# A change to a kernel

A Trainium2 kernel in raw Bass. Each change is traced through the code before it is run; then its result is given, and at the end why.

## The inputs

From the reference program:

~~~python
kernel_name = 'mk_vit_tower_postln_d1_tok_img768_r4_d856a1'
~~~

The reference program's inputs, by name, type and shape:

~~~text
x: float32 [16, 3, 96, 96]
L0_tok_pl_w: float32 [192, 3, 16, 16]
L0_tok_pl_b: float32 [192]
L0_tok_pl_dw: float32 [192, 1, 3, 3]
L0_tok_pl_pw: float32 [192, 192, 1, 1]
L0_tok_pl_pwb: float32 [192]
L0_tok_pg_w1: float32 [192, 768, 1, 1]
L0_tok_pg_b1: float32 [192]
L0_tok_pg_dw: float32 [192, 1, 3, 3]
L0_tok_pg_pw: float32 [192, 192, 1, 1]
L0_tok_pg_pwb: float32 [192]
L0_tok_pg_w2: float32 [192, 192, 1, 1]
L0_tok_pg_b2: float32 [192]
L0_tok_alpha: float32 [1, 192, 1, 1]
L0_tok_f1_dw: float32 [192, 1, 3, 3]
L0_tok_f1_pw: float32 [192, 192, 1, 1]
L0_tok_f1_pwb: float32 [192]
L0_tok_f2_dw: float32 [192, 1, 3, 3]
L0_tok_f2_pw: float32 [192, 192, 1, 1]
L0_tok_f2_pwb: float32 [192]
L0_tok_f3_dw: float32 [192, 1, 3, 3]
L0_tok_f3_pw: float32 [192, 192, 1, 1]
L0_tok_f3_pwb: float32 [192]
L0_tok_ln_g: float32 [192]
L0_tok_ln_b: float32 [192]
L0_tok_cls: float32 [1, 1, 192]
L0_attn_proj_w: float32 [192, 192]
L0_attn_proj_b: float32 [192]
L0_ffn_v_w: float32 [192]
L0_ffn_v_b: float32 []
L0_ffn_gate_w: float32 [192, 8]
L0_ffn_gate_b: float32 [8]
L0_ffn_w1: float32 [8, 192, 768]
L0_ffn_b1: float32 [8, 768]
L0_ffn_w2: float32 [8, 768, 192]
L0_ffn_b2: float32 [8, 192]
L0_ffn_out_w: float32 [2, 192]
L0_ffn_out_b: float32 [192]
L0_ffn_bk_scale: float32 [192]
~~~

## The kernel

This version passes the check below. Parts that the changes do not touch are left out, as marked.

~~~python
from contextlib import ExitStack
import numpy as np
import concourse.bass as bass
from concourse import mybir
F32 = mybir.dt.float32
F32R = mybir.dt.float32r
I32 = mybir.dt.int32
ALU = mybir.AluOpType
ACT = mybir.ActivationFunctionType
AX = mybir.AxisListType
P = 128
B, CIN, PATCH, G = 16, 3, 16, 6
NPX = G * G * B
HPX = NPX // 2
HB = B // 2
D = 192
DB = D - P
KP = CIN * PATCH * PATCH
KT = KP // P
TOK = NPX + B
NT = -(-TOK // P)
LAST = NPX - (NT - 1) * P
SEQ = G * G + 1
E, F = 8, 768
FK = F // P
EPS = 1e-5
K1 = NPX + 1
XW = 2 * P
S = (2 * K1 + E * (P - 1)) // P
NEAR = 2
SPEC = 64 + E + 1
CEN, LGT = D + 1, 2 * D + 1
TW = LGT + E + 1
PE_TAPS = [(-1, 0), (-1, -1), (-1, 1)]
PE_HELPS = [(0, 1), (1, 0), (1, 1), (2, 0), (2, 1)]
TAPS = [(0, 0)] + [(dy, dx) for dy in (-1, 0, 1) for dx in (-1, 0, 1) if (dy, dx) != (0, 0)]
V = {}
# ... lines 38 to 42 left out
NVEC = _n
R_TRI, R_ONE, R_THR, R_IOTA, R_VALID = 0, 2 * P, 3 * P, 3 * P + E * E * NT, 3 * P + E * E * NT + S * (E - 1)
R_HOME, R_SPARE = R_VALID + NT * E, R_VALID + NT * E + 2 * NT
R_COL, R_OFF = R_SPARE + S, R_SPARE + S + NEAR * P
R_POW = R_OFF + NT
NROUTE = R_POW + S
def tower(nc, x, vec, rows, had, w1t, plw, pw, projw, cls, ident, layout, route, w1, b1, w2, b2, outw, xd, yd, out):
    with ExitStack() as ctx:
        def sb(name, shape, dt=F32):
            return ctx.enter_context(nc.sbuf_tensor(name, shape, dt))
        def sem(name):
            return ctx.enter_context(nc.semaphore(name))
        ps = ctx.enter_context(nc.psum_tensor("ps", [P, 8, 512], F32))
# ... lines 56 to 77 left out
        diag_s = sb("diag_s", [P, 18 * P])
        diag = diag_s[:].rearrange("p (f t m k) -> p f t m k", f=3, t=2, m=3)
        zt = w1t_s[:].rearrange("p k c -> p (k c)")[:, 0:NT * D].rearrange("p (t d) -> p t d", t=NT)
        sent = sb("sent", [P, 2, NT, XW])
# ... lines 82 to 98 left out
        zero = sb("zero", [P, XW])
# ... lines 100 to 104 left out
        rk = sb("rk", [P, NT, E])
        sc = sb("sc", [P, 4, NT])
        comb = sb("comb", [P, NT, E])
        combp = sb("combp", [P, NT, SPEC])
        tri = sb("tri", [P, 3, P], F32R)
        pick = sb("pick", [P, NT, E])
# ... lines 111 to 113 left out
        slot = sb("slot", [P, NT, E])
        slot_sum = sb("slot_sum", [P, NT])
        slots = sb("slots", [P, 2, NT], I32)
        tile_cmp = sb("tile_cmp", [1, S, E - 1])
        tile_f = sb("tile_f", [1, S])
        tile_e = sb("tile_e", [1, 2], I32)
        word_f = sb("word_f", [1, 2])
        slot_f = sb("slot_f", [P, 2, NT])
        part = sb("part", [P, 2, NT, E])
        wslot = sb("wslot", [P, 2, NT])
        home_f = sb("home_f", [P, S])
        home = sb("home", [P, S], I32)
        warm = sb("warm", [P, 1])
        vt = sb("vt", [P, NT, P // HB])
        w1_s = sb("w1_s", [P, E, 2, F])
        w1_flat = w1_s[:].rearrange("p e t f -> p (e t f)")
        w2_s = sb("w2_s", [P, E, FK, D])
        w2_flat = w2_s[:].rearrange("p e k d -> p (e k d)")
        xg = arena[:, 0:S * XW].rearrange("p (i c) -> p i c", i=S)
        oh = arena[:, S * XW:S * XW + NEAR * NT * P].rearrange("p (i t s) -> p i t s", i=NEAR, t=NT)
        convf = conv[:].rearrange("p a t c -> p (a t c)")
        hT = convf[:, 0:2 * F].rearrange("p (r f) -> p r f", r=2)
        w1_cur = convf[:, 2 * F + 2 * XW:6 * F + 2 * XW].rearrange("p (r f) -> p r f", r=2)
        xs = convf[:, 2 * F:2 * F + 2 * XW].rearrange("p (r c) -> p r c", r=2)
        yg = diag_s[:, 0:NT * 2 * D].rearrange("p (t w d) -> p t w d", t=NT, w=2)
        vseq = sb("vseq", [64, SEQ])
        ar = sb("ar", [64, SEQ, 2])
        tr = sb("tr", [64, SEQ + 2, 2])
        sw = sb("sw", [64, 2, 2])
        phi = sb("phi", [B, SEQ, 2])
        zz = sb("zz", [B, 6, SEQ])
# ... lines 145 to 149 left out
        d_id = sem("ld_id")
        d_had, d_vec, d_plw, d_pw, d_misc, d_proj, d_ffn, d_cls, d_rows, d_route, d_w1, d_w2 = [
            sem("ld_" + n) for n in ("had", "vec", "plw", "pw", "misc", "proj", "ffn", "cls", "rows", "route", "w1", "w2")]
        d_x = [sem(f"ld_x{k}") for k in range(4)]
        d_clear = sem("slots_cleared")
        d_sent = sem("rows_sent")
        d_xg = [sem(f"ld_slots{k}") for k in range(5)]
        d_yd = sem("y_stored")
        d_yg = [sem(f"ld_y{t}") for t in range(NT)]
        d_out = sem("stored")
        diag_rdy = sem("diag_rdy")
        mid_tap = sem("mid_tap")
        tap_mm = sem("tap_mm")
# ... lines 163 to 172 left out
        v_done = sem("v_done")
        a_done = sem("a_done")
        p_done = sem("p_done")
# ... lines 176 to 196 left out
        home_rdy = sem("home_rdy")
# ... lines 198 to 204 left out
        slots_rdy = sem("slots_rdy")
        tile_e_rdy = sem("tile_e_rdy")
        comb_rdy = sem("comb_rdy")
# ... lines 208 to 219 left out
        y_rdy = sem("y_rdy")
# ... lines 221 to 225 left out
        def vcol(name, i=0, rows=slice(0, P)):
            return vecs[rows, V[name] + i:V[name] + i + 1]
        A, LO, HI = slice(0, P), slice(0, DB), slice(DB, P)
# ... lines 229 to 242 left out
        xg_ps = ps[:, 4, 0:XW]
        y_ps = (ps[:, 5, 0:D], ps[:, 6, 0:D])
        spec_ps = [ps[:, b, o:o + D] for b, o in ((7, 0), (7, D), (4, 0), (4, D), (0, 0))]
        pieces = ((NEAR, NEAR + 1), (NEAR + 1, NEAR + 2), (NEAR + 2, 8), (8, S))
        def load_y(queue, t):
            w = min(P, K1 - t * P)
            row = 1 + 2 * t * P
            queue.dma_start(yg[0:w, t, :, :],
                            yd[row:row + 2 * w, :].rearrange("(p c) d -> p c d", c=2)).then_inc(d_yg[t], 16)
        block = ctx.enter_context(nc.Block())
        @block.sync
        def _(sp):
            sp.dma_start(had_s[:], had).then_inc(d_had, 16)
            sp.dma_start(embed[:, :, 0:D], plw).then_inc(d_plw, 16)
            for g in range(2):
                for kh in range(2):
                    ks = slice(kh * KT // 2, (kh + 1) * KT // 2)
                    sp.dma_start(x_s[:, ks, g * HPX:(g + 1) * HPX], x[g, :, ks, :]).then_inc(d_x[2 * g + kh], 16)
            sp.dma_start(pw_s[:], pw).then_inc(d_pw, 16)
            sp.dma_start(layout_s[:], layout).then_inc(d_misc, 16)
            sp.dma_start(route_s[:], route).then_inc(d_route, 16)
            sp.wait_ge(w1_zero, 1)
            for e in range(E):
                sp.dma_start(w1_s[:, e, 0, :], w1[e, 0:P, :]).then_inc(d_w1, 16)
                sp.dma_start(w1_s[LO, e, 1, :], w1[e, P:D, :]).then_inc(d_w1, 16)
                sp.dma_start(w2_s[:, e, :, :], w2[e]).then_inc(d_w2, 16)
            sp.dma_start(w1_s[DB:DB + 1, :, 1, :], b1).then_inc(d_w1, 16)
            sp.wait_ge(zeroed, 1)
            sp.dma_start(xd.rearrange("(i p) c -> p i c", p=P),
                         zero[:].unsqueeze(1).to_broadcast([P, S, XW])).then_inc(d_clear, 16)
            sp.wait_ge(d_sent, 16 * 2 * NT)
            for k, (a, b) in enumerate(pieces):
                sp.dma_start(xg[:, a:b, :], xd[a * P:b * P, :].rearrange("(i p) c -> p i c", p=P)).then_inc(d_xg[k], 16)
            sp.dma_start(xg[:, 0:NEAR, D:XW],
                         xd[0:NEAR * P, D:XW].rearrange("(i p) c -> p i c", p=P)).then_inc(d_xg[len(pieces)], 16)
            sp.wait_ge(d_yd, 16 * S)
            for t in (0, 2, NT - 1):
                load_y(nc.sync, t)
            for t in (0, 2, NT - 1):
                sp.wait_ge(fin_rdy, t + 1)
                w = min(P, TOK - P * t)
                sp.dma_start(out[t * P:t * P + w, :], zt[0:w, t, :]).then_inc(d_out, 16)
            sp.wait_ge(d_out, 16 * NT)
        def spectral(pool):
            n = 4
            pool.wait_ge(vseq_rdy, 2)
            for i in range(SEQ):
                nc.gpsimd.tensor_tensor(sw[:, 0, :], tr[:, i, :], tr[:, i + 1, :], ALU.add).then_inc(p_done, 1)
                nc.gpsimd.tensor_tensor(sw[:, 1, :], ar[:, i, :], tr[:, i + 1, ::-1], ALU.mult).then_inc(p_done, 1)
                n += 2
                pool.wait_ge(p_done, n)
                nc.gpsimd.tensor_tensor(tr[:, i + 2, :], sw[:, 0, :], sw[:, 1, :], ALU.add).then_inc(p_done, 1)
                n += 1
                pool.wait_ge(p_done, n)
            def link(ins):
                nonlocal n
                ins.then_inc(p_done, 1)
                n += 1
                pool.wait_ge(p_done, n)
            link(nc.gpsimd.tensor_scalar(wi[:, 0:2], tr[0:B, SEQ + 1, :], 2.0 ** -60, None, ALU.mult))
            link(nc.gpsimd.tensor_tensor(wi[:, 2:4], wi[:, 0:2], wi[:, 0:2], ALU.mult))
            link(nc.gpsimd.tensor_tensor(wi[:, 4:5], wi[:, 2:3], wi[:, 3:4], ALU.add))
            link(nc.gpsimd.tensor_tensor(wi[:, 5:6], wi[:, 4:5], neghalf[0:B, NT:NT + 1], ALU.pow))
            link(nc.gpsimd.tensor_copy(phi[:], tr[32:32 + B, SEQ:0:-1, :]))
            th = tr[0:B, 1:SEQ + 1, :]
            link(nc.gpsimd.tensor_tensor(zz[:, 0, :], th[:, :, 0], phi[:, :, 0], ALU.mult))
            link(nc.gpsimd.tensor_tensor(zz[:, 1, :], th[:, :, 1], phi[:, :, 1], ALU.mult))
            link(nc.gpsimd.tensor_tensor(zz[:, 2, :], th[:, :, 0], phi[:, :, 1], ALU.mult))
            link(nc.gpsimd.tensor_tensor(zz[:, 3, :], th[:, :, 1], phi[:, :, 0], ALU.mult))
            link(nc.gpsimd.tensor_tensor(zz[:, 0, :], zz[:, 0, :], zz[:, 1, :], ALU.subtract))
            link(nc.gpsimd.tensor_tensor(zz[:, 1, :], zz[:, 2, :], zz[:, 3, :], ALU.add))
            link(nc.gpsimd.tensor_scalar(wi[:, 6:8], wi[:, 0:2], wi[:, 5:6], 2.0 ** -60, ALU.mult, ALU.mult))
            link(nc.gpsimd.tensor_scalar(zz[:, 2, :], zz[:, 0, :], wi[:, 6:7], None, ALU.mult))
            link(nc.gpsimd.tensor_scalar(zz[:, 3, :], zz[:, 1, :], wi[:, 7:8], None, ALU.mult))
            link(nc.gpsimd.tensor_scalar(zz[:, 4, :], zz[:, 1, :], wi[:, 6:7], None, ALU.mult))
            link(nc.gpsimd.tensor_scalar(zz[:, 5, :], zz[:, 0, :], wi[:, 7:8], None, ALU.mult))
            link(nc.gpsimd.tensor_tensor(ft[:, 0, :], zz[:, 5, :], zz[:, 4, :], ALU.subtract))
            link(nc.gpsimd.tensor_tensor(ft[:, 1, :], zz[:, 2, :], zz[:, 3, :], ALU.add))
            pool.wait_ge(combt_rdy, 1)
            link(nc.gpsimd.tensor_scalar(ft[:], ft[:], 10.0, -10.0, ALU.min, ALU.max))
            for f in range(2):
                r = slice(32 * f, 32 * f + B)
                mask = id_s[0:B, 0:B]
                for g in range(2):
                    nc.gpsimd.tensor_tensor(
                        gm[r, g * HPX:(g + 1) * HPX].rearrange("p (n b) -> p n b", b=HB),
                        ft[:, f, 1:SEQ].unsqueeze(2).to_broadcast([B, SEQ - 1, HB]),
                        mask[:, g * HB:(g + 1) * HB].unsqueeze(1).to_broadcast([B, SEQ - 1, HB]),
                        ALU.mult).then_inc(bk_rdy, 1)
                nc.gpsimd.tensor_tensor(gm[r, NPX:TOK], ft[:, f, 0:1].to_broadcast([B, B]), mask,
                                        ALU.mult).then_inc(bk_rdy, 1)
        @block.gpsimd
        def _(pool):
# ... lines 336 to 373 left out
            def inverse_root(k, grp):
                ts = (slice(0, 2), slice(2, NT))[grp]
                pool.wait_ge(var_rdy, k + 1)
                nc.gpsimd.tensor_tensor(rstd[:, ts], var[:, ts], neghalf[:, ts], ALU.pow).then_inc(rstd_rdy, 1)
# ... lines 378 to 390 left out
            pool.wait_ge(base_rdy, 3)
            nc.gpsimd.tensor_scalar(base[:], base[:], bsum[:, 0:1], None, ALU.subtract).then_inc(base_rdy, 1)
            pool.wait_ge(base_rdy, 4)
            nc.gpsimd.tensor_scalar(shared[:, :], shared[:, :], bsum[:, 1:2], None, ALU.subtract).then_inc(base_rdy, 1)
            pool.wait_ge(base_rdy, 5)
            for k, (c, ts, done) in enumerate(((0, slice(0, 2), 2), (1, slice(0, 2), 4), (0, slice(2, NT), 7),
                                               (1, slice(2, NT), 10))):
                if k:
                    pool.wait_ge(root_rdy, k)
                pool.wait_ge(sq_rdy, done)
                nc.gpsimd.tensor_tensor(root[:, c, ts], sq[:, c, ts], neghalf[:, ts], ALU.pow).then_inc(root_rdy, 1)
            pool.wait_ge(d_clear, 16)
            pool.wait_ge(padded, 11)
            pool.wait_ge(copied, 2 * NT)
            pool.wait_ge(slots_rdy, 2)
            for t in range(NT):
                w = min(P, K1 - t * P)
                for c in range(2):
                    nc.gpsimd.indirect_dma_start(
                        out=xd, out_offset=bass.IndirectOffsetOnAxis(ap=slots[0:w, c, t:t + 1], axis=0),
                        in_=sent[0:w, c, t, :], in_offset=None).then_inc(d_sent, 16)
            pool.wait_ge(d_sent, 16 * 2 * NT)
            spectral(pool)
            pool.wait_ge(home_rdy, 1)
            for i in range(S):
                pool.wait_ge(y_rdy, i + 1)
                nc.gpsimd.indirect_dma_start(
                    out=yd, out_offset=bass.IndirectOffsetOnAxis(ap=home[:, i:i + 1], axis=0),
                    in_=xg[:, i, 0:D], in_offset=None).then_inc(d_yd, 16)
            pool.wait_ge(d_yd, 16 * S)
            inverse_root(0, 0)
            inverse_root(1, 1)
        @block.scalar
        def _(act):
            act.dma_start(w1t_s[:], w1t).then_inc(d_had, 16)
# ... lines 426 to 428 left out
            act.dma_start(projb_s[:], projw[0:1, 2 * D:3 * D]).then_inc(d_proj, 16)
            act.dma_start(cls_s[LAST:LAST + B, :], cls.to_broadcast([B, D])).then_inc(d_cls, 16)
            act.dma_start(rowb[:], rows[0:1, 0:2 * D + E].to_broadcast([P, 2 * D + E])).then_inc(d_rows, 16)
            act.wait_ge(ow_zero, 2)
            bk_row = rows[0:1, 2 * D + E:3 * D + E]
            for f in range(2):
                act.dma_start(ow[32 * f:32 * f + B, :], outw[f:f + 1, :].to_broadcast([B, D])).then_inc(d_ffn, 16)
                act.dma_start(bkr[32 * f:32 * f + B, :], bk_row.to_broadcast([B, D])).then_inc(d_ffn, 16)
            act.dma_start(ow[64:64 + E, :], b2).then_inc(d_ffn, 16)
            act.dma_start(ow[SPEC - 1:SPEC, :], rows[0:1, 3 * D + E:4 * D + E]).then_inc(d_ffn, 16)
# ... lines 439 to 447 left out
            def px(g):
                return slice(g * HPX, (g + 1) * HPX)
            def embed_out(g):
                for t in range(3):
                    act.wait_ge(emb_mm, 3 * g + t + 1)
                    nc.scalar.activation(act_a[:, t, px(g)], ps[:, 4 * g + t, 0:HPX], ACT.Gelu,
                                         bias=vcol("bias1", t)).then_inc(gelu1, 1)
                    act.wait_ge(gelu1, 3 * g + t + 1)
                    middle_tap(g, t, A, V["dw1"])
            def middle_tap(g, t, rows_, taps):
                nc.scalar.activation(act_b[rows_, t, px(g)], act_a[rows_, t, px(g)], ACT.Identity,
                                     scale=vecs[rows_, taps + 9 * t + 4:taps + 9 * t + 5]).then_inc(mid_tap, 1)
            def evacuate(n, bank, dst, rows_, func, bias, scale=1.0):
                act.wait_ge(pw_mm, n)
                nc.scalar.activation(dst, ps[rows_, bank, 0:HPX], func, bias=bias, scale=scale).then_inc(pw_ev, 1)
            def branches(g):
                b, n = 4 * g, 6 * g
                evacuate(n + 1, b + 2, loc[:, 2, px(g)], A, ACT.Gelu, vcol("bias2", 2))
                evacuate(n + 2, b + 1, loc[HI, 1, px(g)], HI, ACT.Gelu, vcol("bias2", 1, HI))
                evacuate(n + 3, b, loc[:, 0, px(g)], A, ACT.Identity, vcol("bias2", 0))
                evacuate(n + 4, b + 1, loc[LO, 1, px(g)], LO, ACT.Identity, vcol("bias2", 1, LO))
                if g == 0:
                    act.wait_ge(gates, 1)
                evacuate(n + 5, b + 2, glob[:, 0, px(g)], A, ACT.Identity, gate[:, 6:7], gate[:, 2:3])
                evacuate(n + 6, b + 3, glob[LO, 1, px(g)], LO, ACT.Identity, gate[LO, 7:8], gate[LO, 3:4])
            def fusion(f, g):
                n, b = 12 + 4 * f + 2 * g, 4 * g
                fn = ACT.Relu if f < 2 else ACT.Identity
                evacuate(n + 1, b, act_a[:, 0, px(g)], A, fn, vcol("fb", 2 * f))
                evacuate(n + 2, b + 1, act_a[LO, 1, px(g)], LO, fn, vcol("fb", 2 * f + 1, LO))
                if f == 0:
                    act.wait_ge(pw_ev, n + 2)
                    for t, rows_ in ((0, A), (1, LO)):
                        middle_tap(g, t, rows_, V["dwf"] + 18)
# ... lines 482 to 506 left out
            def square(c, t, src, rows_):
                nc.scalar.activation(sq_out[rows_, c, t, :], src, ACT.Square, scale=scale,
                                     accum_out=sq[rows_, c, t:t + 1]).then_inc(sq_rdy, 1)
# ... lines 510 to 521 left out
            act.wait_ge(lg_max, 1)
            nc.scalar.activation(comb[:], lg[:], ACT.Exp).then_inc(lg_exp, 1)
            act.wait_ge(zeroed, 1)
            nc.scalar.activation(warm[:], zero[:, 0:1], ACT.Gelu_apprx_tanh)
            def take_rows(i):
                act.wait_ge(xg_mm, i + 1)
                if i >= 2:
                    act.wait_ge(p1_mm, i - 1)
                nc.scalar.copy(xs[:, i % 2, :], xg_ps).then_inc(xs_rdy, 1)
            def first_gelu(i):
                act.wait_ge(p1_mm, i + 1)
                if i >= 2:
                    act.wait_ge(p2_mm, i - 1)
                nc.scalar.activation(hT[:, i % 2, :], p1_ps[i % 2], ACT.Gelu_apprx_tanh).then_inc(hT_rdy, 1)
            take_rows(0)
            for i in range(S):
                if i + 1 == NEAR:
                    first_gelu(i)
                if i + 1 < S:
                    take_rows(i + 1)
                if i + 1 != NEAR:
                    first_gelu(i)
            act.wait_ge(d_yd, 16 * S)
            row = 1 + 2 * (K1 - 1)
            act.dma_start(yg[LAST + 1:LAST + B, NT - 1, :, :].rearrange("p c d -> p (c d)"),
                          yd[row:row + 2, :].rearrange("(o c) d -> o (c d)", o=1).to_broadcast([B - 1, 2 * D])
                          ).then_inc(d_yg[NT - 1], 16)
            for t in (1, 3):
                load_y(nc.scalar, t)
            for t in (1, 3):
                act.wait_ge(fin_rdy, t + 1)
                act.dma_start(out[t * P:(t + 1) * P, :], zt[:, t, :]).then_inc(d_out, 16)
        @block.vector
        def _(dve):
            n = 0
            def own(ins):
                nonlocal n
                n += 1
                ins.then_inc(v_done, 1)
                return n
            def link(ins):
                dve.wait_ge(v_done, own(ins))
            nc.vector.memset(zero[:], 0.0).then_inc(zeroed, 1)
            nc.vector.memset(ones[:], 1.0).then_inc(zeroed, 1)
            nc.vector.memset(unit[:], 0.0).then_inc(unit_rdy, 1)
# ... lines 567 to 577 left out
                def rect(buf, g, t, rows_, dy, dx, sy, sx):
                    y0, y1, x0, x1 = max(0, -dy), G - max(0, dy), max(0, -dx), G - max(0, dx)
                    v = buf[rows_, t, g * HPX:(g + 1) * HPX].rearrange("p (y x) -> p y x", y=G)
                    return v[:, y0 + sy:y1 + sy, (x0 + sx) * HB:(x1 + sx) * HB]
# ... lines 582 to 653 left out
            def norm_stats(src, tiles):
                for t, rows_ in tiles:
                    own(nc.vector.bn_stats(stats[rows_, t, :], src(t, rows_)))
                dve.wait_ge(v_done, n)
                for t, rows_ in tiles:
                    own(nc.vector.bn_aggr(mv[rows_, t, :], stats[rows_, t, :]))
                dve.wait_ge(v_done, n)
                ts = slice(tiles[0][0], tiles[-1][0] + 1)
                nc.vector.tensor_scalar(var[:, ts], mv[:, ts, 1], EPS, None, ALU.add).then_inc(var_rdy, 1)
# ... lines 663 to 671 left out
            def per_token(c):
                return root[:, c, :].unsqueeze(2).to_broadcast([P, NT, E + 1])
# ... lines 674 to 683 left out
            nc.vector.tensor_tensor(vt[:], lgv[:, :, E:E + 1].to_broadcast([P, NT, P // HB]),
                                    blk_s.unsqueeze(1).to_broadcast([P, NT, P // HB]), ALU.mult).then_inc(vt_rdy, 1)
            dve.wait_ge(v_done, n)
            cand = lg[:].unsqueeze(2).to_broadcast([P, NT, E, E])
            for e in range(E):
# ... lines 689 to 694 left out
            own(nc.vector.tensor_reduce(sc[:, 0, :], lg[:], AX.X, ALU.max))
            dve.wait_ge(v_done, n)
            link(nc.vector.tensor_reduce(rk[:], lgt[:], AX.X, ALU.add))
            dve.wait_ge(d_route, 16)
            nc.vector.scalar_tensor_tensor(out=pickr[:], in0=rk[:], scalar=1.5,
                                           in1=route_s[:, R_VALID:R_VALID + NT * E].rearrange("p (t e) -> p t e", t=NT),
                                           op0=ALU.is_lt, op1=ALU.mult).then_inc(pick_rdy, 1)
            own(nc.vector.tensor_scalar(pick[:], rk[:], 1.5, None, ALU.is_lt))
            nc.vector.tensor_tensor(lg[:], lg[:], sc[:, 0, :].unsqueeze(2).to_broadcast([P, NT, E]),
                                    ALU.subtract).then_inc(lg_max, 1)
            dve.wait_ge(lg_exp, 1)
            link(nc.vector.tensor_tensor(comb[:], pick[:], comb[:], ALU.mult))
            link(nc.vector.tensor_reduce(sc[:, 1, :], comb[:], AX.X, ALU.add))
            link(nc.vector.reciprocal(sc[:, 2, :], sc[:, 1, :]))
            link(nc.vector.tensor_tensor(comb[:], comb[:], sc[:, 2, :].unsqueeze(2).to_broadcast([P, NT, E]), ALU.mult))
            dve.wait_ge(padded, 11)
            nc.vector.tensor_copy(combp[:, :, 64:64 + E], comb[:]).then_inc(comb_rdy, 1)
            dve.wait_ge(rank_mm, 1)
            link(nc.vector.tensor_tensor(
# ... lines 714 to 719 left out
            link(nc.vector.tensor_tensor(slot[:], slot[:], pick[:], ALU.mult))
            nc.vector.tensor_reduce(slots[:, 0, :], slot[:], AX.X, ALU.max).then_inc(slots_rdy, 1)
            link(nc.vector.tensor_reduce(slot_sum[:], slot[:], AX.X, ALU.add))
            dve.wait_ge(slots_rdy, 1)
            nc.vector.tensor_tensor(slots[:, 1, :], slot_sum[:], slots[:, 0, :], ALU.subtract).then_inc(slots_rdy, 1)
            dve.wait_ge(slots_rdy, 2)
            link(nc.vector.tensor_tensor(slot_f[:], slots[:], route_s[:, R_OFF:R_OFF + NT].unsqueeze(1).to_broadcast(
                [P, 2, NT]), ALU.add))
# ... lines 728 to 741 left out
            def stage_w1(i):
                expert = words[i // (S // 2)] >> (3 * (i % (S // 2))) & (E - 1)
                if i >= 2:
                    dve.wait_ge(p1_mm, i - 1)
                nc.vector.tensor_copy(w1_cur[:, i % 2, :],
                                      w1_flat[:, bass.ds(expert * (2 * F), 2 * F)]).then_inc(w1_cur_rdy, 1)
            stage_w1(0)
            for i in range(1, NEAR):
                for t in range(NT):
                    own(nc.vector.tensor_scalar(oh[:, i, t, :], column[i], slot_f[:, 1, t:t + 1], None, ALU.is_equal))
                dve.wait_ge(v_done, n)
                for t in range(NT):
                    nc.vector.scalar_tensor_tensor(out=oh[:, i, t, :], in0=column[i], scalar=slot_f[:, 0, t:t + 1],
                                                   in1=oh[:, i, t, :], op0=ALU.is_equal,
                                                   op1=ALU.add).then_inc(near_rdy, 1)
                stage_w1(i)
            dve.wait_ge(slots_rdy, 2)
            for c in range(2):
                link(nc.vector.tensor_tensor(part[:, c, :, :], slot[:],
                                             slots[:, c, :].unsqueeze(2).to_broadcast([P, NT, E]), ALU.is_equal))
                link(nc.vector.tensor_tensor(part[:, c, :, :], part[:, c, :, :], comb[:], ALU.mult))
                own(nc.vector.tensor_reduce(wslot[:, c, :], part[:, c, :, :], AX.X, ALU.add))
            dve.wait_ge(d_ffn, 16 * 7)
            nc.vector.tensor_tensor(ow[:], ow[:], bkr[:], ALU.mult).then_inc(ow_rdy, 1)
            dve.wait_ge(v_mm, 1)
            for r, order in ((slice(0, 32), slice(None)), (slice(32, 64), slice(None, None, -1))):
                own(nc.vector.tensor_scalar(vseq[r, order], v_ps[r, :], vcol("v_b", 0, r), 3.0, ALU.add, ALU.min))
            dve.wait_ge(v_done, n)
            link(nc.vector.tensor_scalar(vseq[:], vseq[:], -3.0, -2.0, ALU.max, ALU.add))
            nc.vector.tensor_copy(ar[:, :, 1], vseq[:]).then_inc(vseq_rdy, 1)
            nc.vector.tensor_scalar(ar[:, :, 0], vseq[:], -1.0, None, ALU.mult).then_inc(vseq_rdy, 1)
            dve.wait_ge(combt_mm, 1)
            nc.vector.tensor_copy(gm[:], combt_ps[:, 0:TOK]).then_inc(combt_rdy, 1)
            link(nc.vector.memset(zt[HI, NT - 1, :], 0.0))
            for i in range(S):
                if i == NEAR:
                    for k in range(len(pieces) + 1):
                        dve.wait_ge(d_xg[k], 16)
                    link(nc.vector.scalar_tensor_tensor(
                        out=home_f[:], in0=xg[:, :, D + 1], scalar=0.0, in1=route_s[:, R_SPARE:R_SPARE + S],
                        op0=ALU.is_equal, op1=ALU.mult))
                    nc.vector.tensor_tensor(home[:], home_f[:], xg[:, :, D + 1], ALU.add).then_inc(home_rdy, 1)
                if i + 2 < S:
                    stage_w1(i + 2)
                dve.wait_ge(p2_mm, i + 1)
                nc.vector.tensor_copy(xg[:, i, 0:D], y_ps[i % 2]).then_inc(y_rdy, 1)
            def zt_src(t, r):
                return zt[r, t, :]
            q = NT - 1
            token_rows = full[:q] + [(q, slice(0, TOK - q * P))]
            def combine(tiles):
                for t, r in tiles:
                    dve.wait_ge(d_yg[t], 16 if t < q else 32)
                    for c in range(2):
                        dve.wait_ge(v_done, n)
                        own(nc.vector.scalar_tensor_tensor(out=zt[r, t, :], in0=yg[r, t, c, :],
                                                           scalar=wslot[r, c, t:t + 1], in1=zt[r, t, :],
                                                           op0=ALU.mult, op1=ALU.add))
                dve.wait_ge(v_done, n)
            def last_norm(tiles, k):
                dve.wait_ge(rstd_rdy, k)
                for t, r in tiles:
                    nc.vector.tensor_scalar(zt[r, t, :], zt[r, t, :], mv[r, t, 0:1], rstd[r, t:t + 1],
                                            ALU.subtract, ALU.mult).then_inc(fin_rdy, 1)
            dve.wait_ge(spec_mm, 1)
            dve.wait_ge(copied, NT)
# ... lines 808 to 816 left out
        def _(pe):
# ... lines 818 to 826 left out
            def embed_half(g):
                for m in range(3):
                    for k in range(KT):
                        if m == 0:
                            pe.wait_ge(d_x[2 * g + k // (KT // 2)], 16)
                        if m == 1 and k == 0 and g == 0:
                            pe.wait_ge(had_cp, 4)
                        last = mm(ps[:, 4 * g + m, 0:HPX], embed[:, k, m * P:(m + 1) * P],
                                  x_s[:, k, g * HPX:(g + 1) * HPX], start=(k == 0), stop=(k == KT - 1))
                    last.then_inc(emb_mm, 1)
            def pointwise(conv_, src, g, bank, ka_tile, m, orows):
                c = slice(g * HPX, (g + 1) * HPX)
                mm(ps[orows, bank, 0:HPX], pw_s[:, conv_, 0, m], src[:, ka_tile, c], start=True, stop=False)
                mm(ps[orows, bank, 0:HPX], pw_s[:, conv_, 1, m], src[:, 1, c],
                   start=False, stop=True).then_inc(pw_mm, 1)
            MA, MB = slice(0, P), slice(P, D)
            def branches(g):
                b = 4 * g
                pe.wait_ge(dw_done, 3 * g + 3)
                pointwise(1, act_b, g, b + 2, 2, MA, A)
                pointwise(1, act_b, g, b + 1, 2, MB, HI)
                pointwise(0, act_b, g, b, 0, MA, A)
                pointwise(0, act_b, g, b + 1, 0, MB, LO)
                pe.wait_ge(pw_ev, 6 * g + 4)
                pointwise(2, loc, g, b + 2, 2, MA, A)
                pointwise(2, loc, g, b + 3, 2, MB, LO)
            def fusion(f, g):
                b = 4 * g
                src = act_b
                pe.wait_ge(dw_done, 6 + 4 * f + 2 * g + 2)
                pointwise(3 + f, src, g, b, 0, MA, A)
                pointwise(3 + f, src, g, b + 1, 0, MB, LO)
            def taps(f, g):
                if f == 0:
                    pe.wait_ge(mixed, 2 * g + 2)
                elif f == 1:
                    pe.wait_ge(pw_ev, 12 + 2 * g + 2)
                else:
                    pe.wait_ge(mixed, 4 + 2 * g + 2)
                pe.wait_ge(diag_rdy, 6 * (f + 1))
                for t, rows_ in ((0, A), (1, LO)):
                    tap_sums((act_a, act_a, glob)[f], g, t, rows_, diag[:, f, t], 4 * g + 2 + t)
            def tap_sums(src, g, t, rows_, mats, bank):
                v = src[rows_, t, g * HPX:(g + 1) * HPX].rearrange("p (y x) -> p y x", y=G)
                o = ps[rows_, bank, 0:HPX].rearrange("p (y x) -> p y x", y=G)
                for m, (dy, dx) in enumerate(PE_TAPS):
                    x0, x1 = max(0, -dx), G - max(0, dx)
                    last = mm(o[:, 1:G, x0 * HB:x1 * HB], mats[rows_, m, 0:rows_.stop],
                              v[:, 0:G - 1, (x0 + dx) * HB:(x1 + dx) * HB],
                              start=(m == 0), stop=(m == len(PE_TAPS) - 1))
                last.then_inc(tap_mm, 1)
# ... lines 878 to 917 left out
            def token_rows(tiles, part):
                for t in tiles:
                    c = slice(t * P, min((t + 1) * P, NPX))
                    o, done = (cen_ps[t], cen_mm) if part.start == 0 else (tok_ps[t], tok_mm)
                    mm(o[tok_rows[t]], act_b[:, 0, c], wt[:, 0, part], start=True, stop=False)
                    mm(o[tok_rows[t]], act_b[:, 1, c], wt[:, 1, part], start=False, stop=True).then_inc(done, 1)
# ... lines 924 to 948 left out
            def pick_rows(i):
                pe.wait_ge(near_rdy, (i + 1) * NT)
                if i:
                    pe.wait_ge(xs_rdy, i)
                for c in range(2):
                    for t in range(NT):
                        last = mm(xg_ps[:, c * P:(c + 1) * P], ht[:, t, c * P:(c + 1) * P], oh[:, i, t, :],
                                  start=(t == 0), stop=(t == NT - 1))
                last.then_inc(xg_mm, 1)
            pe.wait_ge(padded, 11)
            pe.wait_ge(copied, NT)
            pick_rows(0)
            pe.wait_ge(comb_rdy, 1)
            for t in range(NT):
                last = nc.tensor.transpose(combt_ps[:, t * P:(t + 1) * P], combp[:, t, :], id_s[:])
            last.then_inc(combt_mm, 1)
            pe.wait_ge(tile_e_rdy, 1)
            words = [nc.tensor.value_load(tile_e[0:1, k:k + 1], min_val=0, max_val=E ** (S // 2) - 1) for k in range(2)]
            pe.wait_ge(d_w2, 16 * E)
            def turn_rows(i):
                for k, (a, b) in enumerate(pieces):
                    if a == i:
                        pe.wait_ge(d_xg[k], 16)
                if i:
                    pe.wait_ge(xs_rdy, i)
                nc.tensor.transpose(xg_ps[:, 0:P], xg[:, i, 0:P], id_s[:])
                nc.tensor.transpose(xg_ps[:, P:], xg[:, i, P:], id_s[:]).then_inc(xg_mm, 1)
            def first_product(i):
                pe.wait_ge(xs_rdy, i + 1)
                pe.wait_ge(w1_cur_rdy, i + 1)
                if i >= 2:
                    pe.wait_ge(hT_rdy, i - 1)
                for c in range(FK):
                    for k in range(2):
                        last = mm(p1_ps[i % 2][:, c * P:(c + 1) * P],
                                  w1_cur[:, i % 2, k * F + c * P:k * F + (c + 1) * P],
                                  xs[:, i % 2, k * P:(k + 1) * P], start=(k == 0), stop=(k == 1))
                last.then_inc(p1_mm, 1)
            def second_product(i):
                expert = words[i // (S // 2)] >> (3 * (i % (S // 2))) & (E - 1)
                if i == 0:
                    pe.wait_ge(combt_rdy, 1)
                pe.wait_ge(hT_rdy, i + 1)
                if i >= 2:
                    pe.wait_ge(y_rdy, i - 1)
                for k in range(FK):
                    last = mm(y_ps[i % 2], hT[:, i % 2, k * P:(k + 1) * P],
                              w2_flat[:, bass.ds(expert * (FK * D) + k * D, D)], start=(k == 0), stop=(k == FK - 1))
                last.then_inc(p2_mm, 1)
# ... lines 998 to 1018 left out
def haar_matrix():
    k = np.arange(256)[:, None]
    px = np.arange(256)[None, :]
    r, c = px // 16, px % 16
    s = np.zeros((256, 256), np.int64)
    for lv in range(4):
        band = (k >> (2 * (3 - lv))) & 3
        s += (band >> 1) * ((c >> lv) & 1) + (band & 1) * ((r >> lv) & 1)
    return np.where(s % 2, -0.0625, 0.0625).astype(np.float32)
def kernel(**inputs):
# ... lines 1029 to 1033 left out
    def parts(v):
        v = v.reshape(D, -1)
        o = np.zeros((P, 2, v.shape[1]), f32)
        o[:, 0] = v[:P]
        o[:DB, 1] = v[P:]
        return o
    def three(a, g):
        a, g = a.reshape(D, -1), g.reshape(D, -1)
        return np.stack([a[:P], np.concatenate([a[P:], g[P:]]), g[:P]], 1)
    vec = np.zeros((P, NVEC), f32)
    def put(name, v):
        v = v.reshape(P, -1)
        vec[:, V[name]:V[name] + v.shape[1]] = v
# ... lines 1047 to 1080 left out
    route = np.zeros((P, NROUTE), f32)
# ... lines 1082 to 1084 left out
    a, e, k = np.ogrid[0:E, 0:E, 0:NT]
    route[:, R_THR:R_IOTA] = np.where(e < a, P * k, 1 << 20).reshape(1, -1)
    route[:, R_IOTA:R_VALID] = np.repeat(np.arange(S), E - 1)
    valid = np.arange(NT * P).reshape(NT, P).T < K1
    route[:, R_VALID:R_HOME] = np.repeat(valid, E, 1)
    token = np.arange(NT * P).reshape(NT, P).T
    route[:, R_HOME:R_SPARE] = np.concatenate([1 + 2 * token, 2 + 2 * token], 1)
    route[:, R_SPARE:R_COL] = 1 + 2 * K1 + np.arange(S * P).reshape(S, P).T
    route[:, R_COL:R_OFF] = np.arange(NEAR * P)
    route[:, R_OFF:R_POW] = np.where(token < K1, 0, 1 << 20)
    route[:, R_POW:] = E ** (np.arange(S) % (S // 2))
    arrays = {
        "x": x, "vec": vec, "rows": rows, "had": had, "w1t": w1t, "plw": plw, "pw": pw, "projw": projw,
        "cls": t["cls"].reshape(1, D), "ident": ident, "layout": layout, "route": route,
# ... lines 1099 to 1101 left out
    nc = bacc.Bacc("TRN2", target_bir_lowering=False, num_devices=1)
    arrays = {k: np.ascontiguousarray(v) for k, v in arrays.items()}
    args = {k: nc.dram_tensor("in_" + k, v.shape, mybir.dt.from_np(v.dtype), kind="ExternalInput").ap()
            for k, v in arrays.items()}
    out = nc.dram_tensor("out_tokens", (TOK, D), F32, kind="ExternalOutput").ap()
    xd = nc.dram_tensor("slot_rows", (S * P, XW), F32, kind="Internal").ap()
    yd = nc.dram_tensor("slot_results", (1 + 2 * K1 + S * P, D), F32, kind="Internal").ap()
    tower(nc, xd=xd, yd=yd, out=out, **args)
    r = run_bass_kernel_spmd(nc, [{"in_" + k: v for k, v in arrays.items()}], core_ids=[0])
    got = np.asarray(r.results[0]["out_tokens"])
    px = got[:NPX].reshape(2, G * G, HB, D).transpose(0, 2, 1, 3).reshape(B, G * G, D)
    return np.concatenate([got[NPX:][:, None], px], axis=1)
~~~

## The check

Each version is built for the chip and then run in the instruction-level simulator with its race detector on. The run must end, and the outputs must be finite and agree with the reference within bounds. A version can fail by a data race, a semaphore race, a deadlock, NaN or inf, wrong values, a read of memory that it has not written, or a refusal by the build. The simulator fills memory that was never written with NaN and refuses most reads of bytes that still belong to an earlier tile. The race detector takes semaphore waits and drains, with what follows from them, as order. Queue order serves between TensorE's matmuls and transposes, except in the row-tile case below; on another engine it does not order a compute instruction's write after an earlier compute instruction's read, whatever the distance. It also counts as data races, when nothing orders them, two engines on one PSUM bank and 32-partition quadrant, reads included; two matmuls from different row tiles of one tiling mode into one bank and quadrant; and two Pool instructions in which different Q7 cores both read or both write the same 16 partitions, the cores being counted from each operand's start partition. A wait on an engine's compute instruction covers its earlier compute instructions. Most reads of SBUF or PSUM bytes last written under another tensor's name are refused, padding included.

## Change 1, to the kernel above

~~~diff
--- before.py
+++ after.py
@@ -28,6 +28,8 @@
 XW = 2 * P
 S = (2 * K1 + E * (P - 1)) // P
 NEAR = 2
+EARLY = 7
+YROWS = -(-(1 + K1 + S * P) // P) * P
 SPEC = 64 + E + 1
 CEN, LGT = D + 1, 2 * D + 1
 TW = LGT + E + 1
@@ -119,8 +121,7 @@
         tile_e = sb("tile_e", [1, 2], I32)
         word_f = sb("word_f", [1, 2])
         slot_f = sb("slot_f", [P, 2, NT])
-        part = sb("part", [P, 2, NT, E])
-        wslot = sb("wslot", [P, 2, NT])
+        above = sb("above", [P, 3, NT, 2 * E])
         home_f = sb("home_f", [P, S])
         home = sb("home", [P, S], I32)
         warm = sb("warm", [P, 1])
@@ -135,7 +136,9 @@
         hT = convf[:, 0:2 * F].rearrange("p (r f) -> p r f", r=2)
         w1_cur = convf[:, 2 * F + 2 * XW:6 * F + 2 * XW].rearrange("p (r f) -> p r f", r=2)
         xs = convf[:, 2 * F:2 * F + 2 * XW].rearrange("p (r c) -> p r c", r=2)
-        yg = diag_s[:, 0:NT * 2 * D].rearrange("p (t w d) -> p t w d", t=NT, w=2)
+        yg = diag_s[:, 0:NT * D].rearrange("p (t d) -> p t d", t=NT)
+        share = [diag_s[:, NT * D + k * NT * E:NT * D + (k + 1) * NT * E].rearrange("p (t e) -> p t e", t=NT)
+                 for k in range(2)]
         vseq = sb("vseq", [64, SEQ])
         ar = sb("ar", [64, SEQ, 2])
         tr = sb("tr", [64, SEQ + 2, 2])
@@ -153,6 +156,9 @@
         d_x = [sem(f"ld_x{k}") for k in range(4)]
         d_clear = sem("slots_cleared")
         d_sent = sem("rows_sent")
+        d_near = sem("ld_near")
+        picked = sem("picked")
+        shares = sem("shares")
         d_xg = [sem(f"ld_slots{k}") for k in range(5)]
         d_yd = sem("y_stored")
         d_yg = [sem(f"ld_y{t}") for t in range(NT)]
@@ -246,9 +252,7 @@
         pieces = ((NEAR, NEAR + 1), (NEAR + 1, NEAR + 2), (NEAR + 2, 8), (8, S))
         def load_y(queue, t):
             w = min(P, K1 - t * P)
-            row = 1 + 2 * t * P
-            queue.dma_start(yg[0:w, t, :, :],
-                            yd[row:row + 2 * w, :].rearrange("(p c) d -> p c d", c=2)).then_inc(d_yg[t], 16)
+            queue.dma_start(yg[0:w, t, :], yd[1 + t * P:1 + t * P + w, :]).then_inc(d_yg[t], 16)
         block = ctx.enter_context(nc.Block())
         @block.sync
         def _(sp):
@@ -270,11 +274,13 @@
             sp.wait_ge(zeroed, 1)
             sp.dma_start(xd.rearrange("(i p) c -> p i c", p=P),
                          zero[:].unsqueeze(1).to_broadcast([P, S, XW])).then_inc(d_clear, 16)
+            sp.dma_start(yd.rearrange("(i p) d -> p i d", p=P),
+                         zero[:, 0:D].unsqueeze(1).to_broadcast([P, YROWS // P, D])).then_inc(d_clear, 16)
             sp.wait_ge(d_sent, 16 * 2 * NT)
+            sp.dma_start(xg[:, 0:NEAR, D:XW],
+                         xd[0:NEAR * P, D:XW].rearrange("(i p) c -> p i c", p=P)).then_inc(d_near, 16)
             for k, (a, b) in enumerate(pieces):
                 sp.dma_start(xg[:, a:b, :], xd[a * P:b * P, :].rearrange("(i p) c -> p i c", p=P)).then_inc(d_xg[k], 16)
-            sp.dma_start(xg[:, 0:NEAR, D:XW],
-                         xd[0:NEAR * P, D:XW].rearrange("(i p) c -> p i c", p=P)).then_inc(d_xg[len(pieces)], 16)
             sp.wait_ge(d_yd, 16 * S)
             for t in (0, 2, NT - 1):
                 load_y(nc.sync, t)
@@ -283,10 +289,45 @@
                 w = min(P, TOK - P * t)
                 sp.dma_start(out[t * P:t * P + w, :], zt[0:w, t, :]).then_inc(d_out, 16)
             sp.wait_ge(d_out, 16 * NT)
+        def add_result(pool, i):
+            pool.wait_ge(y_rdy, i + 1)
+            if i:
+                pool.wait_ge(d_yd, 16 * i)
+            else:
+                pool.wait_ge(home_rdy, 1)
+            nc.gpsimd.indirect_dma_start(
+                out=yd, out_offset=bass.IndirectOffsetOnAxis(ap=home[:, i:i + 1], axis=0),
+                in_=xg[:, i, 0:D], in_offset=None, compute_op=ALU.add).then_inc(d_yd, 16)
+        def choice_weights(pool):
+            n = 0
+            def link(ins):
+                nonlocal n
+                ins.then_inc(shares, 1)
+                n += 1
+                pool.wait_ge(shares, n)
+            def fold(buf, out):
+                link(nc.gpsimd.tensor_tensor(buf[:, :, 0:4], buf[:, :, 0:4], buf[:, :, 4:8], ALU.add))
+                link(nc.gpsimd.tensor_tensor(buf[:, :, 0:2], buf[:, :, 0:2], buf[:, :, 2:4], ALU.add))
+                link(nc.gpsimd.tensor_tensor(out, buf[:, :, 0:1], buf[:, :, 1:2], ALU.add))
+            link(nc.gpsimd.memset(above[:], 0.0))
+            pool.wait_ge(picked, 1)
+            link(nc.gpsimd.tensor_copy(above[:, 0, :, 0:E], pick[:]))
+            link(nc.gpsimd.tensor_tensor(above[:, 1, :, 0:E], above[:, 0, :, 1:E + 1], above[:, 0, :, 2:E + 2], ALU.add))
+            link(nc.gpsimd.tensor_tensor(above[:, 2, :, 0:E], above[:, 1, :, 0:E], above[:, 1, :, 2:E + 2], ALU.add))
+            link(nc.gpsimd.tensor_tensor(above[:, 0, :, 0:E], above[:, 2, :, 0:E], above[:, 2, :, 4:E + 4], ALU.add))
+            pool.wait_ge(comb_rdy, 1)
+            link(nc.gpsimd.tensor_tensor(share[1], above[:, 0, :, 0:E], comb[:], ALU.mult))
+            link(nc.gpsimd.tensor_tensor(share[0], comb[:], share[1], ALU.subtract))
+            for c in range(2):
+                fold(share[c], sent[:, c, :, D + 2:D + 3])
         def spectral(pool):
             n = 4
             pool.wait_ge(vseq_rdy, 2)
+            done = 0
             for i in range(SEQ):
+                if i % 5 == 4 and done < EARLY:
+                    add_result(pool, done)
+                    done += 1
                 nc.gpsimd.tensor_tensor(sw[:, 0, :], tr[:, i, :], tr[:, i + 1, :], ALU.add).then_inc(p_done, 1)
                 nc.gpsimd.tensor_tensor(sw[:, 1, :], ar[:, i, :], tr[:, i + 1, ::-1], ALU.mult).then_inc(p_done, 1)
                 n += 2
@@ -399,24 +440,21 @@
                     pool.wait_ge(root_rdy, k)
                 pool.wait_ge(sq_rdy, done)
                 nc.gpsimd.tensor_tensor(root[:, c, ts], sq[:, c, ts], neghalf[:, ts], ALU.pow).then_inc(root_rdy, 1)
-            pool.wait_ge(d_clear, 16)
+            pool.wait_ge(d_clear, 32)
             pool.wait_ge(padded, 11)
             pool.wait_ge(copied, 2 * NT)
-            pool.wait_ge(slots_rdy, 2)
-            for t in range(NT):
-                w = min(P, K1 - t * P)
-                for c in range(2):
+            choice_weights(pool)
+            for c in range(2):
+                pool.wait_ge(slots_rdy, c + 1)
+                for t in range(NT):
+                    w = min(P, K1 - t * P)
                     nc.gpsimd.indirect_dma_start(
                         out=xd, out_offset=bass.IndirectOffsetOnAxis(ap=slots[0:w, c, t:t + 1], axis=0),
                         in_=sent[0:w, c, t, :], in_offset=None).then_inc(d_sent, 16)
             pool.wait_ge(d_sent, 16 * 2 * NT)
             spectral(pool)
-            pool.wait_ge(home_rdy, 1)
-            for i in range(S):
-                pool.wait_ge(y_rdy, i + 1)
-                nc.gpsimd.indirect_dma_start(
-                    out=yd, out_offset=bass.IndirectOffsetOnAxis(ap=home[:, i:i + 1], axis=0),
-                    in_=xg[:, i, 0:D], in_offset=None).then_inc(d_yd, 16)
+            for i in range(EARLY, S):
+                add_result(pool, i)
             pool.wait_ge(d_yd, 16 * S)
             inverse_root(0, 0)
             inverse_root(1, 1)
@@ -542,9 +580,7 @@
                 if i + 1 != NEAR:
                     first_gelu(i)
             act.wait_ge(d_yd, 16 * S)
-            row = 1 + 2 * (K1 - 1)
-            act.dma_start(yg[LAST + 1:LAST + B, NT - 1, :, :].rearrange("p c d -> p (c d)"),
-                          yd[row:row + 2, :].rearrange("(o c) d -> o (c d)", o=1).to_broadcast([B - 1, 2 * D])
+            act.dma_start(yg[LAST + 1:LAST + B, NT - 1, :], yd[K1:K1 + 1, :].to_broadcast([B - 1, D])
                           ).then_inc(d_yg[NT - 1], 16)
             for t in (1, 3):
                 load_y(nc.scalar, t)
@@ -699,7 +735,7 @@
             nc.vector.scalar_tensor_tensor(out=pickr[:], in0=rk[:], scalar=1.5,
                                            in1=route_s[:, R_VALID:R_VALID + NT * E].rearrange("p (t e) -> p t e", t=NT),
                                            op0=ALU.is_lt, op1=ALU.mult).then_inc(pick_rdy, 1)
-            own(nc.vector.tensor_scalar(pick[:], rk[:], 1.5, None, ALU.is_lt))
+            nc.vector.tensor_scalar(pick[:], rk[:], 1.5, None, ALU.is_lt).then_inc(picked, 1)
             nc.vector.tensor_tensor(lg[:], lg[:], sc[:, 0, :].unsqueeze(2).to_broadcast([P, NT, E]),
                                     ALU.subtract).then_inc(lg_max, 1)
             dve.wait_ge(lg_exp, 1)
@@ -755,12 +791,6 @@
                                                    in1=oh[:, i, t, :], op0=ALU.is_equal,
                                                    op1=ALU.add).then_inc(near_rdy, 1)
                 stage_w1(i)
-            dve.wait_ge(slots_rdy, 2)
-            for c in range(2):
-                link(nc.vector.tensor_tensor(part[:, c, :, :], slot[:],
-                                             slots[:, c, :].unsqueeze(2).to_broadcast([P, NT, E]), ALU.is_equal))
-                link(nc.vector.tensor_tensor(part[:, c, :, :], part[:, c, :, :], comb[:], ALU.mult))
-                own(nc.vector.tensor_reduce(wslot[:, c, :], part[:, c, :, :], AX.X, ALU.add))
             dve.wait_ge(d_ffn, 16 * 7)
             nc.vector.tensor_tensor(ow[:], ow[:], bkr[:], ALU.mult).then_inc(ow_rdy, 1)
             dve.wait_ge(v_mm, 1)
@@ -775,7 +805,7 @@
             link(nc.vector.memset(zt[HI, NT - 1, :], 0.0))
             for i in range(S):
                 if i == NEAR:
-                    for k in range(len(pieces) + 1):
+                    for k in range(len(pieces)):
                         dve.wait_ge(d_xg[k], 16)
                     link(nc.vector.scalar_tensor_tensor(
                         out=home_f[:], in0=xg[:, :, D + 1], scalar=0.0, in1=route_s[:, R_SPARE:R_SPARE + S],
@@ -783,20 +813,20 @@
                     nc.vector.tensor_tensor(home[:], home_f[:], xg[:, :, D + 1], ALU.add).then_inc(home_rdy, 1)
                 if i + 2 < S:
                     stage_w1(i + 2)
+                if i == 0:
+                    dve.wait_ge(d_near, 16)
                 dve.wait_ge(p2_mm, i + 1)
-                nc.vector.tensor_copy(xg[:, i, 0:D], y_ps[i % 2]).then_inc(y_rdy, 1)
+                nc.vector.tensor_scalar(xg[:, i, 0:D], y_ps[i % 2], xg[:, i, D + 2:D + 3], None,
+                                        ALU.mult).then_inc(y_rdy, 1)
             def zt_src(t, r):
                 return zt[r, t, :]
             q = NT - 1
             token_rows = full[:q] + [(q, slice(0, TOK - q * P))]
             def combine(tiles):
+                dve.wait_ge(v_done, n)
                 for t, r in tiles:
                     dve.wait_ge(d_yg[t], 16 if t < q else 32)
-                    for c in range(2):
-                        dve.wait_ge(v_done, n)
-                        own(nc.vector.scalar_tensor_tensor(out=zt[r, t, :], in0=yg[r, t, c, :],
-                                                           scalar=wslot[r, c, t:t + 1], in1=zt[r, t, :],
-                                                           op0=ALU.mult, op1=ALU.add))
+                    own(nc.vector.tensor_tensor(zt[r, t, :], yg[r, t, :], zt[r, t, :], ALU.add))
                 dve.wait_ge(v_done, n)
             def last_norm(tiles, k):
                 dve.wait_ge(rstd_rdy, k)
@@ -957,6 +987,7 @@
                 last.then_inc(xg_mm, 1)
             pe.wait_ge(padded, 11)
             pe.wait_ge(copied, NT)
+            pe.wait_ge(shares, 10)
             pick_rows(0)
             pe.wait_ge(comb_rdy, 1)
             for t in range(NT):
@@ -1088,8 +1119,8 @@
     valid = np.arange(NT * P).reshape(NT, P).T < K1
     route[:, R_VALID:R_HOME] = np.repeat(valid, E, 1)
     token = np.arange(NT * P).reshape(NT, P).T
-    route[:, R_HOME:R_SPARE] = np.concatenate([1 + 2 * token, 2 + 2 * token], 1)
-    route[:, R_SPARE:R_COL] = 1 + 2 * K1 + np.arange(S * P).reshape(S, P).T
+    route[:, R_HOME:R_SPARE] = np.concatenate([1 + token, 1 + token], 1)
+    route[:, R_SPARE:R_COL] = 1 + K1 + np.arange(S * P).reshape(S, P).T
     route[:, R_COL:R_OFF] = np.arange(NEAR * P)
     route[:, R_OFF:R_POW] = np.where(token < K1, 0, 1 << 20)
     route[:, R_POW:] = E ** (np.arange(S) % (S // 2))
@@ -1105,7 +1136,7 @@
             for k, v in arrays.items()}
     out = nc.dram_tensor("out_tokens", (TOK, D), F32, kind="ExternalOutput").ap()
     xd = nc.dram_tensor("slot_rows", (S * P, XW), F32, kind="Internal").ap()
-    yd = nc.dram_tensor("slot_results", (1 + 2 * K1 + S * P, D), F32, kind="Internal").ap()
+    yd = nc.dram_tensor("slot_results", (YROWS, D), F32, kind="Internal").ap()
     tower(nc, xd=xd, yd=yd, out=out, **args)
     r = run_bass_kernel_spmd(nc, [{"in_" + k: v for k, v in arrays.items()}], core_ids=[0])
     got = np.asarray(r.results[0]["out_tokens"])
~~~

### Trace

1. Hunks in order.
- Constants `EARLY = 7`, `YROWS`.
- `part`, `wslot` go; `above` [P,3,NT,16] comes.
- `yg` shrinks to `diag_s[:, 0:NT*D]`; two `share` views follow it.
- Semaphores `d_near`, `picked`, `shares` are added.
- `load_y` reads one row per token.
- SP also clears `yd`, and moves the near columns first, on `d_near`.
- `add_result`, `choice_weights` are new on Pool; `spectral` interleaves seven adds.
- Pool waits `d_clear` 32, then scatters choice 0 before choice 1.
- ACT's class row load is one row wide.
- `pick` signals `picked`; the weight block on DVE goes; the evacuation multiplies by `xg[:, i, D+2:D+3]`; `combine` is one add.
- PE waits `shares` 10 before `pick_rows(0)`.
- Home and spare indices and `yd`'s size change.

2. Sizes. TOK = 592, NT = 5, LAST = 64, K1 = 577, S = (1154+1016)//128 = 16. The last spare row is 1+577+2047 = 2625, so 2626 rows are needed; YROWS = 21·128 = 2688. The clear rearranges 2688 into 21×128 evenly, with `zero[:, 0:D]` broadcast to [P,21,192]. All home rows are in range.

3. Are the weights right? After the memset, above0[e] = p[e]. above1[e] = p[e+1]+p[e+2]; above2[e] = above1[e]+above1[e+2] = p[e+1..e+4]; above0[e] = above2[e]+above2[e+4] = p[e+1..e+8]. Columns 8 to 15 stay zero, and the highest index read is 11. With two picks this is 1 at the lower expert and 0 at the higher. `share[1]` is thus the lower expert's weight and `share[0]` the higher's. `slots[:, 0]` is a max of `slot`, whose values grow with the expert, so choice 0 is the higher expert. The pairing matches.

4. `shares` count: memset 1, copy 2, three adds 5, share[1] 6, share[0] 7, fold of c=0 8, 9, 10, fold of c=1 11 to 13. PE's wait at 10 covers `sent[:, 0, :, D+2]`. PE waits only `copied` NT before `pick_rows`, half of 2·NT, consistent with `ht` being the choice-0 half (its definition is left out). The c=1 fold writes the other half, disjoint.

5. Does the new nonzero column 194 disturb the first product? It becomes contraction row 66 of k=1. Column 193 already carried a nonzero home index against row 65, and `w1_s` has data only in rows 0..63 plus b1 in row 64; the loads wait on `w1_zero`. Row 65 had to be zero already; row 66 is in the same zeroed block as far as shown. The product is unchanged.

6. Could `comb` be NaN in partitions 80..127 of tile 4, and leak through a zero of `oh` in `pick_rows`? The lines building `lg` are left out. If those rows are equal finite logits, exp gives 1, some picks exist, the sum is positive and `comb` is finite. They were already transposed through `combp`. No printed line makes them NaN; a small residual risk.

7. Pool reads `pick` and `comb`. `pick` increments `picked`, and Pool waits 1. Pool waits `comb_rdy` 1, issued after the last link on `comb`. No printed line later rewrites either. On DVE, `pick` no longer raises `v_done`; its next DVE reader follows `dve.wait_ge(lg_exp, 1)`, and ACT's exp waited `lg_max`, raised by the DVE instruction after `pick`. That covers it.

8. `share` occupies `diag_s` columns 960 to 1039, once PE tap matrices. Pool writes it after `comb_rdy`; the logits come from token matmuls, which follow the taps in PE order and are waited on by DVE. So the reads of `diag` are behind it. `yg` occupies 0..959, disjoint from `share`. Same tensor name, so no foreign-name read.

9. Can PE's wait close a cycle? Pool before signal 10 needs `d_clear` 32 (SP, behind `zeroed` and loads), `padded`, `copied` 10, `picked`, `comb_rdy`. DVE reaches `comb_rdy` before it needs anything from `pick_rows`; `combt_mm` is waited on much later. `copied` increments lie in left-out lines, but ACT's printed route from `lg_max` onward has none. No cycle appears.

10. Adds inside `spectral`: i = 4, 9, 14, 19, 24, 29, 34 gives seven, all below SEQ = 37, equal to EARLY; the tail runs 7..15. Add 0 waits `y_rdy` 1 and `home_rdy` 1; DVE gives home at i = 2 after p2_mm 2. DVE's tile loop awaits PE and DMA only. Would PE wait for `bk_rdy` before tile 6? `spec_ps` uses bank 4 columns 0..383, which overlap `xg_ps`, so those products cannot sensibly precede the last turned tile; the exact lines are left out. By then at least seven results do not depend on Pool. `vseq_rdy` precedes DVE's loop. No deadlock is seen.

11. Accumulating DMA ordering. Add i waits `d_yd` 16·i, the full count of all earlier ones. The Trainium skill's DMA page warns that an accumulate loses concurrent writes, and that repeated indices in one DMA lose addends. Here the full semaphore wait handles the first. For the second, a tile belongs to one expert, so a token appears once in it; empty slots take distinct spare rows. The issue is from Pool, where that page allows accumulation. The `yd` clear is covered by `d_clear` 32, and both clears must finish to reach it.

12. DVE evacuation: scalar `xg[:, i, D+2:D+3]` for tiles 0 and 1 comes from the `d_near` load, awaited at i = 0. For i ≥ 2 the four `d_xg` waits at i == NEAR cover it; home reads tiles 0 and 1 under `d_near` too. Output columns 0..191 do not touch 194. One PSUM tensor and one SBUF pointer scalar are legal. Empty slots have weight 0 from the clear and finite y.

13. Scatter: choice 0 waits `slots_rdy` 1, choice 1 waits 2; DVE writes `slots[:, 1]` while `slots[:, 0]` is read, disjoint bytes. `sent` is final after link 13.

14. Tail: tile 4 loads w = 65 rows, 513..577 of `yd`; ACT broadcasts row 577 to partitions 65..79. `d_yg[4]` reaches 32. `combine` waits `v_done` once, each tile is separate, and a wait precedes the norm. The removed block's waits served only `part` and `wslot`. Space grows by 960 − 360 = 600 bytes per partition; the total cannot be formed.

15. Nothing found fails. The riskiest access is the accumulating scatter, closed by `pool.wait_ge(d_yd, 16 * i)` with `d_clear` 32; next are the unseen rows of `comb`. The forecast is a pass.

Verdict before the run: it passes the check (chance of passing: 77 in 100).

### Result

The version failed with a data race.

~~~text
RaceCondition: Serialization hazard (Pool instruction with Q7 core 2 reading SBUF partitions 32-47 then Pool instruction with Q7 core 0 reading SBUF partitions 32-47): the earlier instruction completes at semaphore $127 >= 112 and engine Pool has only waited for $127 >= 96 when the current instruction issues; two Q7 cores both reading, or both writing, the same 16 SBUF partitions at the same time can corrupt data and hang the Pool engine (seen on trn2 hardware). Make the Pool engine wait for the earlier instruction's completion before it issues the current one.
Earlier instruction:
I-455 :  PL DMACopy out=[dt.float32@slot_results_set:[[192, 2688], [1, 192]]] in=[dt.float32@arena_set+1536:[[5760, 128], [1, 192]], dt.int32@home_set+6:[[16, 128], [1, 1]], R[Pool_last_index_453]] queue=qPoolDynamic mode=Copy oob_is_err=True cce_op=AluOpType.add single_packet=False ant_dge_precooked=False  update:S[y_stored]+=16
Current instruction:
I-479 :  PL TensorCopy wait:S[p_done]>=119 out=[dt.float32@phi_set:[[74, 16], [1, 74]]] in=[dt.float32@tr_set+2570:[[78, 16], [-2, 37], [1, 2]]]  update:S[p_done]++1
~~~

## Trying a fix

The earlier instruction, I-455, is an accumulating row scatter from `arena` that completes at `y_stored` 112, which is 16 · 7. It is therefore `add_result(pool, 6)`, issued at i = 34 of `spectral`. It reads all 128 partitions from partition 0, so Q7 core 2 serves 32-47. Before it, Pool waited `d_yd` only to 16 · 6 = 96. The current instruction, I-479, is the copy into `phi`: `tr[32:32 + B, ...]` starts at partition 32, so core 0 reads 32-47. The preceding `link` waits only count `p_done`. Moving seven adds inside `spectral` set this off; formerly all stores followed it. The repair can supply a Pool wait for 112 before the copy. Earlier compute operands start at partition 0, and the later `gm` slices at 32 are writes, so the wait belongs directly before the copy.

~~~diff
--- before.py
+++ after.py
@@ -345,4 +345,5 @@
             link(nc.gpsimd.tensor_tensor(wi[:, 4:5], wi[:, 2:3], wi[:, 3:4], ALU.add))
             link(nc.gpsimd.tensor_tensor(wi[:, 5:6], wi[:, 4:5], neghalf[0:B, NT:NT + 1], ALU.pow))
+            pool.wait_ge(d_yd, 16 * EARLY)
             link(nc.gpsimd.tensor_copy(phi[:], tr[32:32 + B, SEQ:0:-1, :]))
             th = tr[0:B, 1:SEQ + 1, :]
~~~

The wait to 112 covers the seventh add, and the adds before it were each awaited, so no scatter is in flight at the shifted read. All seven increments come from scatters already issued, so the wait closes no cycle; add 7 repeats the same count. No space is added. The remaining risks are a later fault in the tail adds or combined values, and non-finite `comb` rows reaching `pick_rows`, whose sources are partly left out. A pass is likely. Chance of passing: 84 in 100.

The patched version passed the check.

The run confirms that one wait, `pool.wait_ge(d_yd, 16 * EARLY)`, removes the hazard and that no other fault was hidden behind it in this check; the patched version was not run on a chip. The patch cures the fault. All seven early adds stay inside `spectral`, and the seventh may still overlap the trips and links before the copy. Only its overlap with the copy and what follows is given up.

## Why change 1 failed

The deciding rule is stated in the check: two Pool instructions may not have different Q7 cores reading the same 16 partitions unordered, with cores counted from each operand's start partition.

The copy into `phi` also stands in the passing kernel. There `pool.wait_ge(d_sent, 16 * 2 * NT)` completed the row scatters before `spectral`, and every `yd` scatter came after it.

This kernel was not run on a chip, so whether this pair would fail there is not shown.

The trace in hindsight. Step 10 counted the seven adds but tested them only for deadlock. Step 11 closed their order with "Add i waits `d_yd` 16·i, the full count of all earlier ones", which orders adds against one another and leaves the seventh open. No step set an add beside the Pool compute instructions that follow it in `spectral`, although the adds had been moved there.

Step 15 then named the accumulating scatter as riskiest and closed it with that same wait, so the closure was too narrow: it assumed the last early add needed no completion before the tail.

The printed code showed the fault. After i = 34 the next `d_yd` wait in the failing version is in `add_result(pool, 7)`, past the whole of `spectral`, with the partition-32 read of `tr` in between. The recounts of 16 tiles, 10 `shares`, 2626 rows and 600 bytes hold.

To carry over. When a Pool-issued DMA is moved among Pool compute instructions, find the wait that completes each DMA. For an indirect scatter such as this one, look among the compute operands issued before that wait for one that reads 16 SBUF partitions which the scatter reads too, and whose start partition gives those partitions to a different Q7 core. Different start partitions alone are no fault.
